# A change to a kernel

A Trainium2 kernel in raw Bass for eight cores. Each change is traced through the code before it is run; then its result is given, and at the end why.

## The inputs

From the reference program:

~~~python
kernel_name = 'mk_seq_postln_d1_jaxref_1024_578cf6'
def setup_inputs(seed: int = 0):
    np.random.seed(seed)
    _w = jnp.asarray
    def _L0_attn_setup():
        import jax, jax.numpy as jnp
        import numpy as np
        import math
        BATCH, L, D_IN, N_STATE, D_OUT = (16, 2048, 1024, 1024, 1024)
        INIT_SCALE = 0.5
        CLAMP = 1000000.0
        LN_EPS = 1e-05
        key = jax.random.key(seed)
        ku, ka, kb, kc = jax.random.split(key, 4)
        u = jax.random.normal(ku, (BATCH, L, D_IN), dtype=jnp.float32)
        A_diag = jax.random.normal(ka, (N_STATE,), dtype=jnp.float32) * 0.1
        Bmat = jax.random.normal(kb, (N_STATE, D_IN), dtype=jnp.float32) * (INIT_SCALE / math.sqrt(D_IN))
        Cmat = jax.random.normal(kc, (D_OUT, N_STATE), dtype=jnp.float32) * (INIT_SCALE / math.sqrt(D_IN))
        Dmat = jnp.zeros((D_OUT, D_IN), dtype=jnp.float32)
        h0 = jnp.zeros((N_STATE,), dtype=jnp.float32)
        ln_gamma = jnp.ones((D_OUT,), dtype=jnp.float32)
        ln_beta = jnp.zeros((D_OUT,), dtype=jnp.float32)
        return {'u': u, 'A_diag': A_diag, 'Bmat': Bmat, 'Cmat': Cmat, 'Dmat': Dmat, 'h0': h0, 'ln_gamma': ln_gamma, 'ln_beta': ln_beta}
    _L0_attn_in = _L0_attn_setup()
    def _L0_ffn_setup():
        import jax, jax.numpy as jnp
        import numpy as np
        B, T, H = (2, 2048, 1024)
        I = 4096
        HEADS = 4
        RET = 128
        NUM_EXPERTS = 4096
        NUM_KEYS = 64
        K = 8
        key = jax.random.key(seed)
        ks = jax.random.split(key, 7)
        return {'hidden_states': jax.random.normal(ks[0], (B, T, H), jnp.float32), 'W_up': jax.random.normal(ks[1], (I, H), jnp.float32) * 0.02, 'W_down': jax.random.normal(ks[2], (H, I), jnp.float32) * 0.02, 'W_q': jax.random.normal(ks[3], (HEADS * RET, H), jnp.float32) * 0.02, 'keys': jax.random.normal(ks[4], (HEADS, NUM_KEYS, 2, RET // 2), jnp.float32) * 0.02, 'down_embed': jax.random.normal(ks[5], (NUM_EXPERTS, H), jnp.float32) * 0.02, 'up_embed': jax.random.normal(ks[6], (NUM_EXPERTS, H), jnp.float32) * 0.02}
    _L0_ffn_in = _L0_ffn_setup()
    _d = {
        "L0_attn_u": _L0_attn_in["u"],
        "L0_attn_A_diag": _L0_attn_in["A_diag"],
        "L0_attn_Bmat": _L0_attn_in["Bmat"],
        "L0_attn_Cmat": _L0_attn_in["Cmat"],
        "L0_attn_Dmat": _L0_attn_in["Dmat"],
        "L0_attn_h0": _L0_attn_in["h0"],
        "L0_attn_ln_gamma": _L0_attn_in["ln_gamma"],
        "L0_attn_ln_beta": _L0_attn_in["ln_beta"],
        "L0_ffn_W_up": _L0_ffn_in["W_up"],
        "L0_ffn_W_down": _L0_ffn_in["W_down"],
        "L0_ffn_W_q": _L0_ffn_in["W_q"],
        "L0_ffn_keys": _L0_ffn_in["keys"],
        "L0_ffn_down_embed": _L0_ffn_in["down_embed"],
        "L0_ffn_up_embed": _L0_ffn_in["up_embed"],
    }
    _x0 = _d["L0_attn_u"]
    _d["L0_attn_u"] = jax.random.normal(jax.random.fold_in(jax.random.key(seed), 1), (4, 4096, 1024), dtype=_x0.dtype)
    del _x0
    return _d
~~~

## The kernel

This version passes the check below. Parts that the changes do not touch are left out, as marked.

~~~python
import numpy as np
from contextlib import ExitStack
import concourse.bass as bass
import concourse.mybir as mybir
from concourse.bass_utils import run_bass_kernel_spmd
F32 = mybir.dt.float32
BF16 = mybir.dt.bfloat16
U16 = mybir.dt.uint16
AF = mybir.ActivationFunctionType
ALU = mybir.AluOpType
AX = mybir.AxisListType
D = 1024
T = 2048
CH = 512
NCH = T // CH
NT = T // 128
KC = D // 128
E = 4096
HEADS = 4
NR = 4
NCY = NR * NCH
EPS = 1e-5
CLAMP = 1e6
XS = 60000.0
LN_XS = float(np.log(60000.0))
LN_TOP = float(np.log(65000.0))
# ... lines 27 to 34 stand in the diff
    afmv = dt("afmv", [128, KC], F32, "ExternalInput")
# ... lines 36 to 50 stand in the diff
    xy_h = dt("xy_h", [NT, 128, 1024], U16, "Internal")
    ctx = ExitStack()
    sb = lambda n, s, d_: ctx.enter_context(nc.sbuf_tensor(n, s, d_))
    sem = lambda n: ctx.enter_context(nc.semaphore(n))
    arena = sb("arena", [128, 205 * 512], BF16)
    def at(kb, cols, d_):
        size = 4 if d_ == F32 else 2
        lo = int(kb * 512)
        ap = arena[:, lo:lo + cols * size // 2]
        return ap if d_ == BF16 else ap.bitcast(d_)
    acc = [at(4 * i, D, F32) for i in range(NT)]
    wg, wu, wd, we = (at(64 + 16 * i, KC * D, BF16) for i in range(4))
# ... lines 63 to 69 stand in the diff
    utk = at(176, D, F32)
    wk = at(180, KC * 512, BF16)
    x1b = [at(188 + 2 * i, D, BF16) for i in range(2)]
    stage = [at(192 + 2 * i, D, BF16) for i in range(2)]
    ex = at(196, 800, F32)
    cand = at(199.25, 256, F32)
    mx8 = at(200.25, 64, F32)
    r8 = at(200.5, 32, F32)
    dm4 = at(200.75, 4, F32)
    den4 = at(200.8125, 4, F32)
    rden = at(200.875, 4, F32)
# ... lines 81 to 92 stand in the diff
    spa = sb("spa", [128, KC], F32)
    selv_sb = sb("selv_sb", [128, 1], F32)
    id_b = sb("id_b", [128, 128], BF16)
# ... lines 96 to 102 stand in the diff
    pre_bank = [ps[0], ps[1], ps[2], ps[3]]
    s_vec, s_gb, s_id, s_wq, s_keys = sem("s_vec"), sem("s_gb"), sem("s_id"), sem("s_wq"), sem("s_keys")
    s_bmt = [sem("s_bmt%d" % i) for i in range(4)]
    s_cmt, s_dmt = sem("s_cmt"), sem("s_dmt")
    s_uT = [sem("s_uT0"), sem("s_uT1")]
    s_utk, s_softplus = sem("s_utk"), sem("s_softplus")
    s_bu, s_scan, s_carry, s_init2 = sem("s_bu"), sem("s_scan"), sem("s_carry"), sem("s_init2")
    s_fold, s_wk = sem("s_fold"), sem("s_wk")
    s_y, s_gelu, s_sq, s_ln, s_x1b, s_x1 = (sem("s_y"), sem("s_gelu"), sem("s_sq"), sem("s_ln"),
                                            sem("s_x1b"), sem("s_x1"))
    s_tr, s_trev, s_sims, s_c1, s_ex, s_x2, s_c2 = (sem("s_tr"), sem("s_trev"), sem("s_sims"), sem("s_c1"),
                                                    sem("s_ex"), sem("s_x2"), sem("s_c2"))
    s_x1st = [sem("s_x1st0"), sem("s_x1st1")]
    s_xyst = sem("s_xyst")
    s_wg = [sem("s_wg0"), sem("s_wg1")]
    s_wu = [sem("s_wu0"), sem("s_wu1")]
    s_wd = [sem("s_wd0"), sem("s_wd1")]
    s_we = [sem("s_we0"), sem("s_we1")]
# ... lines 121 to 124 left out
    s_mask, s_arg, s_silu, s_pair, s_stok, s_str, s_sT = (sem("s_mask"), sem("s_arg"), sem("s_silu"), sem("s_pair"),
                                                          sem("s_stok"), sem("s_str"), sem("s_sT"))
# ... lines 127 to 134 stand in the diff
    def out_order(n):
        if n in (3, 7, 11):
# ... lines 137 to 143 left out
    def sync_all(sp):
        for dst, src in ((a_fm[:], afmv), (h0_fm[:], h0fm), (h02_fm[:], h0v2), (selv_sb[:], selv)):
            sp.dma_start(dst, src).then_inc(s_vec, 16)
# ... lines 147 to 179 stand in the diff
                    sp.wait_ge(s_arg, q - 2)
                    load_xy(sp, q)
    def store_x1t(sp, i):
        sp.wait_ge(s_trev, i + 1)
        sp.dma_start(x1t_h[i], stage[i % 2]).then_inc(s_x1st[i % 2], 16)
    def store_xy(sp, i):
        sp.wait_ge(s_c2, 3 * (i + 1))
        sp.wait_ge(s_x2, i + 1)
        sp.dma_start(xy_h[i], xyo).then_inc(s_xyst, 16)
    def load_x1T(sp, n):
        c = n % NCH
        sp.dma_start(x1T[n % 2].rearrange("p (t c) -> p t c", t=4),
                     x1t_h[4 * c:4 * c + 4].rearrange("t p c -> p t c")).then_inc(s_x1T[n % 2], 16)
    def load_xy(sp, q):
        if q < NT:
            sp.wait_ge(s_xyst, 16 * (q + 1))
# ... lines 196 to 213 stand in the diff
        for j in range(1, 4):
            load_bmt(g, j)
        load_uT(g, 1)
# ... lines 217 to 233 stand in the diff
            if i in (3, 7):
                g.wait_ge(s_y, i + 1)
# ... lines 236 to 267 stand in the diff
        g.wait_ge(s_sq, i + 1)
        g.tensor_scalar(s[:, 3:4], s[:, 0:1], s[:, 1:2], 1.0 / D, ALU.add, ALU.mult).then_inc(s_small, 1)
        g.wait_ge(s_small, b + 1)
        g.tensor_scalar(s[:, 4:5], s[:, 3:4], s[:, 3:4], s[:, 2:3], ALU.mult, ALU.subtract).then_inc(s_small, 1)
        g.wait_ge(s_small, b + 2)
        g.tensor_scalar(s[:, 4:5], s[:, 4:5], -1.0, EPS, ALU.mult, ALU.add).then_inc(s_small, 1)
        g.wait_ge(s_small, b + 3)
        g.tensor_tensor(s[:, 5:6], s[:, 4:5], mhalf[:], ALU.pow).then_inc(s_small, 1)
        g.wait_ge(s_ls, 2 * (i + 1))
        g.tensor_scalar(s[:, 12:13], s[:, 10:11], 1.0 / D, None, ALU.mult).then_inc(s_small, 1)
        g.wait_ge(s_small, b + 5)
        g.tensor_scalar(s[:, 13:14], s[:, 12:13], s[:, 12:13], s[:, 11:12], ALU.mult, ALU.subtract).then_inc(s_small, 1)
        g.wait_ge(s_small, b + 6)
        g.tensor_scalar(s[:, 13:14], s[:, 13:14], -1.0, EPS, ALU.mult, ALU.add).then_inc(s_small, 1)
        g.wait_ge(s_small, b + 7)
        g.tensor_tensor(s[:, 6:7], s[:, 13:14], mhalf[:], ALU.pow).then_inc(s_small, 1)
        g.wait_ge(s_small, b + 8)
# ... lines 285 to 291 stand in the diff
        g.tensor_scalar(s[:, 13:14], s[:, 12:13], s[:, 12:13], s[:, 11:12], ALU.mult, ALU.subtract).then_inc(s_small2, 1)
        g.wait_ge(s_small2, b + 2)
        g.tensor_scalar(s[:, 13:14], s[:, 13:14], -1.0, EPS, ALU.mult, ALU.add).then_inc(s_small2, 1)
        g.wait_ge(s_small2, b + 3)
        g.tensor_tensor(s[:, 6:7], s[:, 13:14], mhalf[:], ALU.pow).then_inc(s_small2, 1)
        g.wait_ge(s_small2, b + 4)
        g.tensor_scalar(s[:, 7:8], s[:, 12:13], s[:, 6:7], -1.0, ALU.mult, ALU.mult).then_inc(s_small2, 1)
    def pe_bu(t, g, n, bank):
        if n == 0:
            t.wait_ge(s_uT[g % 2], 16 * (g // 2 + 1))
# ... lines 302 to 308 stand in the diff
        t.wait_ge(s_scan, blk(NCH + c, n) - 2)
        pe_bu(t, NCH + c, n, ps[n % 2])
    def pe_y(t, i):
        c = i // 4
        o = (i % 4) * 128
        if i == 0:
            t.wait_ge(s_dmt, 16)
        for h in range(2):
            bank = ps[2 + 2 * (i % 2) + h]
            if i >= 2:
                t.wait_ge(s_gelu, 2 * (i - 2) + h + 1)
# ... lines 320 to 326 left out
            if i % 4 == 0:
                t.wait_ge(s_scan, blk(NCH + c, KC - 1))
# ... lines 329 to 331 left out
        m.then_inc(s_y, 1)
    def pe_fold(t):
        t.wait_ge(s_wq, 16)
        t.wait_ge(s_keys, 16)
        for kc in range(KC):
            bank = ps[6] if kc % 2 == 0 else ps[5]
            if kc >= 2:
                t.wait_ge(s_wk, kc - 1)
            for jb in range(8):
                m = t.matmul(bank[:, jb * 64:(jb + 1) * 64],
# ... lines 342 to 347 stand in the diff
            t.wait_ge(s_id, 16)
        else:
            t.wait_ge(s_trev, i)
        for k in range(KC):
            m = t.transpose(ptr[:, k * 128:(k + 1) * 128], x1b[i % 2][:, k * 128:(k + 1) * 128], id_b[:])
        m.then_inc(s_tr, 1)
    def pe_sims(t, i):
# ... lines 355 to 364 stand in the diff
        q = 4 * n + tt
        if tt == 0:
            t.wait_ge(s_x1T[n % 2], 16 * (n // 2 + 1))
        for h in range(2):
# ... lines 369 to 371 left out
                t.wait_ge(s_gev, 2 * q + h - 1)
            if tt == 0 and n % NCH == 0:
# ... lines 374 to 380 stand in the diff
            t.wait_ge(s_wu[i // 4], 16 * (n // NCH + 1))
        if n > 0 or i >= 2:
            t.wait_ge(s_h, n * 8 + i - 1)
        else:
# ... lines 385 to 391 stand in the diff
        tt, h = out_order(n)[k]
        idx = n * 8 + k
        bank = ps[4 + idx % 3]
        if k == 0:
            t.wait_ge(s_h, (n + 1) * 8)
        if n % NCH == 0:
            t.wait_ge(s_wd[h], 16 * (n // NCH + 1))
            t.wait_ge(s_we[h], 16 * (n // NCH + 1))
        if idx == 0:
            t.wait_ge(s_gelu, 2 * NT)
            t.wait_ge(s_c1, 6 * NT)
        elif idx >= 3:
# ... lines 404 to 414 stand in the diff
        if q == 0:
            t.wait_ge(s_trev, NT)
        else:
            t.wait_ge(s_sT, q)
        for ec in range(KC):
            m = t.transpose(ptr[:, ec * 128:(ec + 1) * 128], stok[q % 2][:, ec * 128:(ec + 1) * 128], id_b[:])
        m.then_inc(s_str, 1)
    def tensor_all(t):
# ... lines 423 to 428 left out
        for n in range(KC):
            if n == 0:
# ... lines 431 to 456 stand in the diff
        pe_g(t, 1, 1)
        pe_str(t, 0)
# ... lines 459 to 477 left out
        for tt in range(1, 4):
# ... lines 479 to 509 left out
    def act_gelu(sc, i):
        for h in range(2):
            if h == 0:
                sc.wait_ge(s_y, i + 1)
# ... lines 514 to 521 stand in the diff
        sc.wait_ge(s_small, 9 * (i + 1))
        if i >= 2:
            sc.wait_ge(s_tr, i - 1)
        sc.activation(x1b[i % 2], acc[i], AF.Identity, bias=st[i % 2][:, 7:8], scale=st[i % 2][:, 6:7]).then_inc(s_x1b, 1)
# ... lines 526 to 532 stand in the diff
    def act_trev(sc, i):
        sc.wait_ge(s_tr, i + 1)
        if i >= 2:
            sc.wait_ge(s_x1st[i % 2], 16 * (i // 2))
            sc.wait_ge(s_sims, i - 1)
        sc.activation(stage[i % 2], ptr[:], AF.Copy).then_inc(s_trev, 1)
    def act_exp(sc, i):
        sc.wait_ge(s_c1, 6 * (i + 1))
        sc.activation(ex, ex, AF.Exp).then_inc(s_ex, 1)
        sc.wait_ge(s_ex, i + 1)
        if i > 0:
            sc.wait_ge(s_xyst, 16 * i)
        src = ex[:, 0:256].rearrange("p (h i) -> p i h", h=HEADS)
        sc.activation(xyo_x.rearrange("p (i h b) -> p i h b", h=HEADS, b=2),
                      src[:, :, :, None].to_broadcast([128, 64, HEADS, 2]), AF.Copy, scale=XS).then_inc(s_x2, 1)
    def act_gev(sc, n, tt):
        q = 4 * n + tt
        if q >= 6:
            sc.wait_ge(s_arg, q - 5)
        for h in range(2):
            sc.wait_ge(s_g, 2 * q + h + 1)
            sc.activation(gbuf[q % 6][:, h * 512:(h + 1) * 512], ps[h][:], AF.Copy).then_inc(s_gev, 1)
    def act_silu(sc, q):
        sc.wait_ge(s_arg, q + 1)
        sc.activation(mw[q % 2], mw[q % 2], AF.Silu, scale=1.0 / XS).then_inc(s_silu, 1)
    def act_h(sc, n, i):
        sc.wait_ge(s_up, n * 8 + i + 1)
        sc.activation(hs[:, i * CH:(i + 1) * CH], ps[2 + i % 2][:], AF.Silu).then_inc(s_h, 1)
    def act_sT(sc, q):
        sc.wait_ge(s_str, q + 1)
        if q >= 6:
            sc.wait_ge(s_outp, out_after(q - 6))
        elif q == 0:
            sc.wait_ge(s_x1st[0], 16 * 8)
            sc.wait_ge(s_x1st[1], 16 * 8)
# ... lines 568 to 585 stand in the diff
        sc.wait_ge(s_softplus, 2)
        sc.activation(spa[:], spa[:], AF.Ln).then_inc(s_softplus, 1)
        for i in range(NT):
            act_gelu(sc, i)
            if i == 0:
                for kc in range(KC):
# ... lines 592 to 621 stand in the diff
        act_sT(sc, 1)
        act_silu(sc, 2)
        act_gev(sc, 1, 3)
        act_sT(sc, 2)
        act_silu(sc, 3)
# ... lines 627 to 643 left out
        for i in range(8):
            act_h(sc, 2, i)
            if i == 1:
                act_sT(sc, 8)
            if i == 2:
                act_silu(sc, 9)
            if i == 5:
                act_sT(sc, 9)
# ... lines 652 to 660 stand in the diff
        done = 4 * ((n - 1) % NCH)
        last = n - 1 >= (NR - 1) * NCH
        act_gev(sc, n, 0)
        if n == 3:
            act_silu(sc, q - 2)
        act_gev(sc, n, 1)
        act_sT(sc, q - 2)
        act_gev(sc, n, 2)
        act_gev(sc, n, 3)
# ... lines 670 to 688 stand in the diff
            if i == 1:
# ... lines 690 to 700 stand in the diff
        if g == 0:
            initial = h0_fm[:, n:n + 1]
        elif g == NCH:
# ... lines 704 to 708 left out
        v.tensor_tensor_scan(dst, a_fm[:, n:n + 1].to_broadcast([128, CH]), bank[:], initial,
                             ALU.mult, ALU.add).then_inc(s_scan, 1)
        v.wait_ge(s_scan, k)
        v.tensor_copy(carry[:, n:n + 1], dst[:, CH - 1:CH]).then_inc(s_carry, 1)
# ... lines 713 to 716 left out
    def dve_norm(v, i):
        b = 4 * i
        s = st[i % 2]
        z = acc[i]
        v.wait_ge(s_small, 9 * i + 4)
        if i == 0:
            v.wait_ge(s_gb, 32)
        v.scalar_tensor_tensor(z, z, s[:, 3:4], gam, ALU.subtract, ALU.mult).then_inc(s_ln, 1)
        v.wait_ge(s_ln, b + 1)
        v.scalar_tensor_tensor(z, z, s[:, 5:6], bet, ALU.mult, ALU.add).then_inc(s_ln, 1)
        v.wait_ge(s_ln, b + 2)
        v.tensor_scalar(z, z, -CLAMP, CLAMP, ALU.max, ALU.min).then_inc(s_ln, 1)
        v.wait_ge(s_ln, b + 3)
        v.wait_ge(s_utk, 16 * (i + 1))
# ... lines 731 to 736 stand in the diff
        mxy = mx8[:, 32:64].rearrange("p (h a) -> p h a", h=HEADS)
        r8v = r8.rearrange("p (h a) -> p h a", h=HEADS)
        v.wait_ge(s_sims, i + 1)
        for jb in range(8):
            m = v.max(out=mx8[:, jb * 8:(jb + 1) * 8], in_=psim[:, jb * 64:(jb + 1) * 64])
        m.then_inc(s_c1, 1)
        v.wait_ge(s_c1, b + 1)
        v.tensor_tensor(cand.rearrange("p (h a b) -> p h a b", h=HEADS, a=8),
                        mxx[:, :, :, None].to_broadcast([128, HEADS, 8, 8]),
                        mxy[:, :, None, :].to_broadcast([128, HEADS, 8, 8]), ALU.add).then_inc(s_c1, 1)
        v.wait_ge(s_c1, b + 2)
        for h in range(HEADS):
            m = v.max(out=r8[:, h * 8:(h + 1) * 8], in_=cand[:, h * 64:(h + 1) * 64])
        m.then_inc(s_c1, 1)
        v.wait_ge(s_c1, b + 3)
        if i > 0:
            v.wait_ge(s_x2, i)
        v.scalar_tensor_tensor(dm4, r8v[:, :, 7], LN_XS, mxx[:, :, 0], ALU.add, ALU.subtract).then_inc(s_c1, 1)
        v.tensor_tensor(ex[:, 768:800].rearrange("p (h a) -> p h a", h=HEADS), r8v,
                        r8v[:, :, 0:1].to_broadcast([128, HEADS, 8]), ALU.subtract)
        v.tensor_tensor(ex[:, 0:256].rearrange("p (h j) -> p h j", h=HEADS), sx,
                        mxx[:, :, 0:1].to_broadcast([128, HEADS, 64]), ALU.subtract)
        v.tensor_tensor(ex[:, 256:512].rearrange("p (h j) -> p h j", h=HEADS), sy,
                        mxy[:, :, 0:1].to_broadcast([128, HEADS, 64]), ALU.subtract)
        v.wait_ge(s_c1, b + 4)
        v.tensor_tensor(ex[:, 512:768].rearrange("p (h j) -> p h j", h=HEADS),
                        dm4[:, :, None].to_broadcast([128, HEADS, 64]), sy, ALU.subtract).then_inc(s_c1, 1)
        v.wait_ge(s_c1, b + 5)
        v.tensor_scalar(ex[:, 512:768], ex[:, 512:768], LN_TOP, None, ALU.min).then_inc(s_c1, 1)
    def dve_c2(v, i):
        b = 3 * i
        v.wait_ge(s_ex, i + 1)
        v.reduce_sum(den4, ex[:, 768:800].rearrange("p (h a) -> p h a", h=HEADS), axis=AX.X).then_inc(s_c2, 1)
        if i > 0:
            v.wait_ge(s_xyst, 16 * i)
        v.tensor_scalar(xyo_t, ex[:, 512:768], -1.5, 0.0, ALU.add, ALU.max)
        v.wait_ge(s_c2, b + 1)
        v.reciprocal(rden, den4).then_inc(s_c2, 1)
        v.wait_ge(s_c2, b + 2)
        v.tensor_tensor(xyo_y.rearrange("p (h j) -> p h j", h=HEADS),
                        ex[:, 256:512].rearrange("p (h j) -> p h j", h=HEADS),
                        rden[:, :, None].to_broadcast([128, HEADS, 64]), ALU.mult).then_inc(s_c2, 1)
# ... lines 779 to 796 left out
    def dve_second(v, n, tt):
# ... lines 798 to 801 left out
        v.tensor_tensor(m3, m3, y[:, None, :].to_broadcast([128, 16, 256]), ALU.mult).then_inc(s_mask, 1)
    def dve_arg(v, n, tt):
# ... lines 804 to 808 left out
        v.tensor_tensor(m4, m4, g3[:, :, None, :].to_broadcast([128, 16, HEADS, 64]), ALU.mult).then_inc(s_arg, 1)
    def dve_sum(v, q):
        m3 = mw[q % 2].rearrange("p (i k) -> p i k", k=256)
        v.wait_ge(s_silu, q + 1)
        v.tensor_tensor(m3[:, :, 0:128], m3[:, :, 0:128], m3[:, :, 128:256], ALU.add).then_inc(s_pair, 1)
        if q >= 2:
            v.wait_ge(s_str, q - 1)
        v.wait_ge(s_pair, q + 1)
        v.tensor_tensor(stok[q % 2].rearrange("p (i j) -> p i j", j=64), m3[:, :, 0:64], m3[:, :, 64:128],
                        ALU.add).then_inc(s_stok, 1)
    def dve_acc(v, n, k):
        tt, h = out_order(n)[k]
        idx = n * 8 + k
        a = acc[4 * (n % NCH) + tt][:, h * 512:(h + 1) * 512]
        v.wait_ge(s_outp, idx + 1)
        if n < NCH:
            v.wait_ge(s_x1, NT)
        else:
            v.wait_ge(s_acc, (n - NCH + 1) * 8)
        v.tensor_tensor(a, a, ps[4 + idx % 3][:], ALU.add).then_inc(s_acc, 1)
        if n == NCY - 1 and h == 1:
            dve_stats2(v, n, tt)
# ... lines 831 to 848 stand in the diff
        v.wait_ge(s_softplus, 3)
        v.tensor_scalar(a_fm[:], spa[:], -1.0, None, ALU.mult).then_inc(s_softplus, 1)
        v.wait_ge(s_softplus, 4)
        for g in range(NCH):
            for n in range(KC):
                dve_scan(v, g, n, xs[1][:, 0:CH], pre_bank[n % 4])
        v.wait_ge(s_carry, blk(NCH - 1, KC - 1))
        for n in range(KC):
            m = v.scalar_tensor_tensor(init2[:, n:n + 1], carry[:, n:n + 1], selv_sb[:, 0:1],
                                       h02_fm[:, n:n + 1], ALU.mult, ALU.add)
        m.then_inc(s_init2, 1)
        v.wait_ge(s_init2, 1)
        for n in range(KC):
            dve_own_scan(v, 0, n)
# ... lines 863 to 880 stand in the diff
        dve_gates(v, 1, 1, 0, (6, 7))
        dve_gates(v, 1, 2, None, ())
        dve_gates(v, 1, 3, 1, (0, 1))
        dve_gates(v, 2, 0, 1, (2, 3, 4, 5))
        dve_gates(v, 2, 1, 1, (6, 7))
# ... lines 886 to 895 left out
    def dve_gates(v, n, tt, n_out, ks):
        q = 4 * n + tt
        ks = list(ks)
        late = len(ks) == 2
        dve_select(v, n, tt)
        if len(ks) == 4:
            dve_acc(v, n_out, ks[0])
        dve_first(v, n, tt)
        if q > 0:
            dve_sum(v, q - 1)
        if len(ks) == 4:
            dve_acc(v, n_out, ks[1])
        dve_second(v, n, tt)
        if ks:
            dve_acc(v, n_out, ks[0] if late else ks[2])
        dve_arg(v, n, tt)
        if ks:
            dve_acc(v, n_out, ks[1] if late else ks[3])
# ... lines 914 to 920 left out
def shard_inputs(inputs):
    f32 = lambda x: np.ascontiguousarray(np.asarray(x, dtype=np.float32))
    u = f32(inputs["L0_attn_u"])
    Bm = f32(inputs["L0_attn_Bmat"])
    Cm = f32(inputs["L0_attn_Cmat"])
    Dm = f32(inputs["L0_attn_Dmat"])
# ... lines 927 to 930 left out
    Wup = f32(inputs["L0_ffn_W_up"])
    Wdn = f32(inputs["L0_ffn_W_down"])
    Wq = f32(inputs["L0_ffn_W_q"])
    keys = f32(inputs["L0_ffn_keys"])
    de = f32(inputs["L0_ffn_down_embed"])
    ue = f32(inputs["L0_ffn_up_embed"])
    fm = lambda v: np.ascontiguousarray(v.reshape(KC, 128).T)
    kp = np.zeros((128, 512), np.float32)
    for p in range(2):
        for h in range(HEADS):
# ... lines 941 to 964 stand in the diff
    return in_maps
def kernel(**inputs):
# ... lines 967 to 971 left out
    for c in range(8):
        b, half = c // 2, c % 2
        out[b, half * T:(half + 1) * T] = np.asarray(res.results[c]["out"])
    return out
~~~

## The check

Each version is built for the chip and then run in the instruction-level simulator with its race detector on. The run must end, and the outputs must be finite and agree with the reference within bounds. A version can fail by a data race, a semaphore race, a deadlock, NaN or inf, wrong values, a read of memory that it has not written, or a refusal by the build. The simulator fills memory that was never written with NaN and refuses most reads of bytes that still belong to an earlier tile.

## Change 1, to the kernel above

~~~diff
--- before.py
+++ after.py
@@ -27,8 +27,8 @@
 def build_nc():
     nc = bass.Bass("TRN2", target_bir_lowering=False, dynamic_dma_scratch_size=16384)
     dt = lambda n, s, d_, k: nc.dram_tensor(n, s, d_, kind=k).ap()
-    u_own = dt("u_own", [D, T], F32, "ExternalInput")
-    u_pre = dt("u_pre", [D, T], F32, "ExternalInput")
+    u_own = dt("u_own", [NCH, 128, KC * CH], F32, "ExternalInput")
+    u_pre = dt("u_pre", [NCH, 128, KC * CH], F32, "ExternalInput")
     u_tok = dt("u_tok", [T, D], F32, "ExternalInput")
     selv = dt("selv", [128, 1], F32, "ExternalInput")
     h0v2 = dt("h0v2", [128, KC], F32, "ExternalInput")
@@ -36,15 +36,15 @@
     h0fm = dt("h0fm", [128, KC], F32, "ExternalInput")
     grow = dt("grow", [1, D], F32, "ExternalInput")
     brow = dt("brow", [1, D], F32, "ExternalInput")
-    bmt = dt("bmt", [D, D], F32, "ExternalInput")
-    cmt = dt("cmt", [D, D], F32, "ExternalInput")
-    dmt = dt("dmt", [D, D], F32, "ExternalInput")
-    wq = dt("wq", [512, D], F32, "ExternalInput")
+    bmt = dt("bmt", [4, 128, KC * 256], F32, "ExternalInput")
+    cmt = dt("cmt", [128, KC * D], F32, "ExternalInput")
+    dmt = dt("dmt", [128, KC * D], F32, "ExternalInput")
+    wq = dt("wq", [128, 4 * D], F32, "ExternalInput")
     keyspad = dt("keyspad", [128, 512], F32, "ExternalInput")
-    det = dt("det", [D, E], F32, "ExternalInput")
-    uem = dt("uem", [E, D], F32, "ExternalInput")
-    wupt = dt("wupt", [D, E], F32, "ExternalInput")
-    wdnt = dt("wdnt", [E, D], F32, "ExternalInput")
+    det = dt("det", [2 * NR, 128, KC * 512], F32, "ExternalInput")
+    uem = dt("uem", [2 * NR, 128, KC * 512], F32, "ExternalInput")
+    wupt = dt("wupt", [2 * NR, 128, KC * 512], F32, "ExternalInput")
+    wdnt = dt("wdnt", [2 * NR, 128, KC * 512], F32, "ExternalInput")
     identm = dt("identm", [128, 128], F32, "ExternalInput")
     out_h = dt("out", [T, D], F32, "ExternalOutput")
     x1t_h = dt("x1t_h", [NT, 128, D], BF16, "Internal")
@@ -63,7 +63,7 @@
     bmt_s, cmt_s, dmt_s = wu, wd, we
     wq_s = at(56, 4 * D, BF16)
     keys_s = at(52, 512, BF16)
-    x1T = [at(128, 4 * D, BF16), at(194, 4 * D, BF16)]
+    x1T = [at(128, 4 * D, BF16), at(154, 4 * D, BF16)]
     uT = [at(136 + 8 * i, KC * CH, BF16) for i in range(2)]
     xs = [at(152 + 8 * i, KC * CH, BF16) for i in range(2)]
     gam, bet = at(168, D, F32), at(172, D, F32)
@@ -81,12 +81,14 @@
     xyo = at(201, 1024, U16)
     junk = at(203, D, BF16)
     xyo_x, xyo_y, xyo_t = xyo[:, 0:512], xyo[:, 512:768].bitcast(BF16), xyo[:, 768:1024]
+    bn2 = [at(200 + i / 16, 12, F32) for i in range(2)]
     xy = [at(136 + 2 * i, 1024, U16) for i in range(3)]
     gbuf = [at(142 + 2 * i, 1024, BF16) for i in range(6)]
-    mw = [at(154 + 8 * i, 4096, BF16) for i in range(2)]
-    hs = at(170, KC * CH, BF16)
-    stok = [at(178 + 2 * i, 1024, BF16) for i in range(2)]
-    sT = [at(182 + 2 * i, 1024, BF16) for i in range(6)]
+    mw = [at(162 + 8 * i, 4096, BF16) for i in range(2)]
+    hs = at(178, KC * CH, BF16)
+    stok = [at(203 - 2 * i, 1024, BF16) for i in range(2)]
+    sT = [at(186 + 2 * i, 1024, BF16) for i in range(6)]
+    junk2 = at(198, 1024, BF16)
     a_fm = sb("a_fm", [128, KC], F32)
     h0_fm = sb("h0_fm", [128, KC], F32)
     h02_fm = sb("h02_fm", [128, KC], F32)
@@ -96,7 +98,8 @@
     mhalf = sb("mhalf", [128, 1], F32)
     carry = sb("carry", [128, KC], F32)
     init2 = sb("init2", [128, KC], F32)
-    st = [sb("st%d" % i, [128, 32], F32) for i in range(2)]
+    st = [sb("st%d" % i, [128, 16], F32) for i in range(2)]
+    st2 = [sb("st2%d" % i, [128, 16], F32) for i in range(4)]
     ps = [ctx.enter_context(nc.psum_tensor("ps%d" % i, [128, 512], F32)) for i in range(7)]
     ptr = ctx.enter_context(nc.psum_tensor("ptr", [128, 1024], BF16))
     psim = ps[6]
@@ -127,8 +130,7 @@
     s_ln2, s_fin, s_out = sem("s_ln2"), sem("s_fin"), sem("s_out")
     s_mhalf, s_small, s_ls, s_root2, s_ls2, s_small2 = (sem("s_mhalf"), sem("s_small"), sem("s_ls"), sem("s_root2"),
                                                         sem("s_ls2"), sem("s_small2"))
-    kview = lambda ap: ap.rearrange("(k p) c -> p k c", p=128)
-    half = lambda w, h: w.rearrange("p (k c) -> p k c", k=KC)[:, :, h * 512:(h + 1) * 512]
+    half = lambda w, h: w[:, h * KC * 512:(h + 1) * KC * 512]
     blk = lambda g, n: g * KC + n + 1
     def next_blocks(i):
         return range(*((0, 0), (0, 3), (3, 6), (6, 8))[i % 4]) if i // 4 + 1 < NCH else ()
@@ -147,33 +149,34 @@
         sp.wait_ge(s_bu, blk(1, KC - 1))
         sp.dma_start(gam, grow.to_broadcast([128, D])).then_inc(s_gb, 16)
         sp.dma_start(bet, brow.to_broadcast([128, D])).then_inc(s_gb, 16)
-        for i in range(NT + 3):
-            if i < NT:
-                if i > 0:
-                    sp.wait_ge(s_ln, 4 * i)
-                sp.dma_start(utk, u_tok[i * 128:(i + 1) * 128, :]).then_inc(s_utk, 16)
-            if 0 <= i - 2 < NT:
-                store_x1t(sp, i - 2)
-            if i == 6:
+        for i in range(NT):
+            if i > 0:
+                sp.wait_ge(s_ln, 4 * i)
+            sp.dma_start(utk, u_tok[i * 128:(i + 1) * 128, :]).then_inc(s_utk, 16)
+            if i >= 3:
+                store_x1t(sp, i - 3)
+            if i == 8:
                 sp.wait_ge(s_x1st[0], 32)
                 sp.wait_ge(s_x1st[1], 32)
                 load_x1T(sp, 0)
-            if i == 13:
+            if i >= 5:
+                store_xy(sp, i - 5)
+            if i == 14:
                 sp.wait_ge(s_y, 12)
                 load_xy(sp, 0)
                 load_xy(sp, 1)
                 load_xy(sp, 2)
-            if i >= 3:
-                store_xy(sp, i - 3)
+        sp.wait_ge(s_y, NT)
+        load_x1T(sp, 1)
+        for i in range(NT - 5, NT):
+            if i >= NT - 3:
+                store_x1t(sp, i)
+            store_xy(sp, i)
         for n in range(NCY):
             if n + 1 < NCY:
-                if n == 0:
-                    sp.wait_ge(s_xyst, 16 * NT)
-                    sp.wait_ge(s_x1st[0], 16 * 8)
-                    sp.wait_ge(s_x1st[1], 16 * 8)
-                else:
+                if n > 0:
                     sp.wait_ge(s_up, n * 8)
-                load_x1T(sp, n + 1)
+                    load_x1T(sp, n + 1)
             for t in range(4):
                 q = 4 * n + t + 3
                 if q < 4 * NCY:
@@ -196,18 +199,11 @@
         sp.dma_start(xy[q % 3], xy_h[(q // 4 % NCH) * 4 + q % 4]).then_inc(s_xy[q % 3], 16)
     def load_uT(g, i):
         u = u_pre if i < NCH else u_own
-        c = i % NCH
-        g.dma_start(uT[i % 2].rearrange("p (k t) -> p k t", k=KC),
-                    kview(u[:, c * CH:(c + 1) * CH])).then_inc(s_uT[i % 2], 16)
+        g.dma_start(uT[i % 2], u[i % NCH]).then_inc(s_uT[i % 2], 16)
     def load_bmt(g, j):
-        g.dma_start(bmt_s.rearrange("p (k c) -> p k c", k=KC)[:, :, j * 256:(j + 1) * 256],
-                    kview(bmt[:, j * 256:(j + 1) * 256])).then_inc(s_bmt[j], 16)
-    def load_cols(g, dst, src, r, sems):
-        for h in range(2):
-            lo = r * 1024 + h * 512
-            g.dma_start(half(dst, h), kview(src[:, lo:lo + 512])).then_inc(sems[h], 16)
-    def load_rows(g, dst, src, r, h, sems):
-        g.dma_start(half(dst, h), kview(src[r * 1024:(r + 1) * 1024, h * 512:(h + 1) * 512])).then_inc(sems[h], 16)
+        g.dma_start(bmt_s[:, j * KC * 256:(j + 1) * KC * 256], bmt[j]).then_inc(s_bmt[j], 16)
+    def load_half(g, dst, src, r, h, sems):
+        g.dma_start(half(dst, h), src[2 * r + h]).then_inc(sems[h], 16)
     def pool_all(g):
         load_bmt(g, 0)
         load_uT(g, 0)
@@ -217,17 +213,18 @@
         g.dma_start(id_b[:], identm).then_inc(s_id, 16)
         g.wait_ge(s_bu, blk(0, KC - 1))
         load_uT(g, 2)
-        g.dma_start(dmt_s.rearrange("p (k c) -> p k c", k=KC), kview(dmt)).then_inc(s_dmt, 16)
+        g.dma_start(dmt_s, dmt).then_inc(s_dmt, 16)
         g.wait_ge(s_bu, blk(1, KC - 1))
         load_uT(g, 3)
-        g.dma_start(cmt_s.rearrange("p (k c) -> p k c", k=KC), kview(cmt)).then_inc(s_cmt, 16)
+        g.dma_start(cmt_s, cmt).then_inc(s_cmt, 16)
         g.wait_ge(s_bu, blk(2, KC - 1))
         load_uT(g, 4)
-        g.dma_start(wq_s.rearrange("p (k c) -> p k c", k=4), kview(wq)).then_inc(s_wq, 16)
+        g.dma_start(wq_s, wq).then_inc(s_wq, 16)
         g.dma_start(keys_s, keyspad).then_inc(s_keys, 16)
         g.wait_ge(s_bu, blk(3, KC - 1))
         load_uT(g, 5)
-        load_cols(g, wg, det, 0, s_wg)
+        for h in range(2):
+            load_half(g, wg, det, 0, h, s_wg)
         g.memset(mhalf[:], -0.5).then_inc(s_mhalf, 1)
         g.wait_ge(s_mhalf, 1)
         for i in range(NT):
@@ -236,32 +233,40 @@
                 load_uT(g, 6 + i // 4)
             if i == 12:
                 g.wait_ge(s_bu, blk(7, KC - 1))
-                load_cols(g, wu, wupt, 0, s_wu)
+                for h in range(2):
+                    load_half(g, wu, wupt, 0, h, s_wu)
             pool_small(g, i)
         g.wait_ge(s_y, NT)
         for h in range(2):
-            load_rows(g, wd, wdnt, 0, h, s_wd)
-            load_rows(g, we, uem, 0, h, s_we)
+            load_half(g, wd, wdnt, 0, h, s_wd)
+            load_half(g, we, uem, 0, h, s_we)
         for r in range(1, NR):
             n = r * NCH
             g.wait_ge(s_g, n * 8)
-            load_cols(g, wg, det, r, s_wg)
+            for h in range(2):
+                load_half(g, wg, det, r, h, s_wg)
             g.wait_ge(s_up, n * 8)
-            load_cols(g, wu, wupt, r, s_wu)
+            for h in range(2):
+                load_half(g, wu, wupt, r, h, s_wu)
             for h in range(2):
                 g.wait_ge(s_outp, (n - 1) * 8 + 4 * (h + 1))
-                load_rows(g, wd, wdnt, r, h, s_wd)
-                load_rows(g, we, uem, r, h, s_we)
+                load_half(g, wd, wdnt, r, h, s_wd)
+                load_half(g, we, uem, r, h, s_we)
         for i in range(NT):
             if i < 12:
                 pool_small2(g, i)
             else:
-                s = st[i % 2]
+                s = st2[i % 4]
                 g.wait_ge(s_ln2, 4 * (i - 12) + 3)
-                g.tensor_tensor(s[:, 6:7], s[:, 22:23], mhalf[:], ALU.pow).then_inc(s_root2, 1)
-            g.wait_ge(s_fin, i + 1)
-            g.dma_start(out_h[i * 128:(i + 1) * 128, :], acc[i]).then_inc(s_out, 16)
+                g.tensor_tensor(s[:, 6:7], s[:, 14:15], mhalf[:], ALU.pow).then_inc(s_root2, 1)
+            if i >= 2:
+                store_out(g, i - 2)
+        store_out(g, NT - 2)
+        store_out(g, NT - 1)
         g.wait_ge(s_out, 16 * NT)
+    def store_out(g, i):
+        g.wait_ge(s_fin, i + 1)
+        g.dma_start(out_h[i * 128:(i + 1) * 128, :], acc[i]).then_inc(s_out, 16)
     def pool_small(g, i):
         b = 9 * i
         s = st[i % 2]
@@ -285,7 +290,9 @@
         g.tensor_scalar(s[:, 7:8], s[:, 12:13], s[:, 6:7], -1.0, ALU.mult, ALU.mult).then_inc(s_small, 1)
     def pool_small2(g, i):
         b = 5 * i
-        s = st[i % 2]
+        s = st2[i % 4]
+        if i >= 4:
+            g.wait_ge(s_fin, i - 3)
         g.wait_ge(s_ls2, 2 * (i + 1))
         g.tensor_scalar(s[:, 12:13], s[:, 10:11], 1.0 / D, None, ALU.mult).then_inc(s_small2, 1)
         g.wait_ge(s_small2, b + 1)
@@ -302,7 +309,7 @@
         if g == 0 and n % 2 == 0:
             t.wait_ge(s_bmt[n // 2], 16)
         for kc in range(KC):
-            m = t.matmul(bank[:], bmt_s[:, kc * D + n * 128: kc * D + (n + 1) * 128],
+            m = t.matmul(bank[:], bmt_s[:, (n // 2) * KC * 256 + kc * 256 + (n % 2) * 128:][:, 0:128],
                          uT[g % 2][:, kc * CH:(kc + 1) * CH], start=(kc == 0), stop=(kc == KC - 1))
         m.then_inc(s_bu, 1)
     def pe_own_bu(t, c, n):
@@ -342,6 +349,7 @@
                              wq_s[:, (jb // 2) * D + kc * 128:(jb // 2) * D + (kc + 1) * 128],
                              keys_s[:, jb * 64:(jb + 1) * 64], start=True, stop=True)
             m.then_inc(s_fold, 1)
+    sim_bank = lambda i: ps[{NT - 3: 4, NT - 2: 5}.get(i, 6)]
     def pe_tr(t, i):
         t.wait_ge(s_x1b, i + 1)
         if i == 0:
@@ -355,10 +363,14 @@
         t.wait_ge(s_trev, i + 1)
         if i == 0:
             t.wait_ge(s_wk, KC)
+        elif i in (NT - 3, NT - 2):
+            t.wait_ge(s_gelu, 2 * NT)
+        elif i == NT - 1:
+            t.wait_ge(s_c1, 6 * (NT - 3))
         else:
             t.wait_ge(s_c1, 6 * i)
         for kc in range(KC):
-            m = t.matmul(psim[:], stage[i % 2][:, kc * 128:(kc + 1) * 128], wk[:, kc * 512:(kc + 1) * 512],
+            m = t.matmul(sim_bank(i)[:], stage[i % 2][:, kc * 128:(kc + 1) * 128], wk[:, kc * 512:(kc + 1) * 512],
                          start=(kc == 0), stop=(kc == KC - 1))
         m.then_inc(s_sims, 1)
     def pe_g(t, n, tt):
@@ -374,7 +386,7 @@
                 t.wait_ge(s_wg[h], 16 * (n // NCH + 1))
             for kc in range(KC):
                 m = t.matmul(ps[h][:], x1T[n % 2][:, tt * D + kc * 128: tt * D + (kc + 1) * 128],
-                             wg[:, kc * D + h * 512: kc * D + (h + 1) * 512], start=(kc == 0), stop=(kc == KC - 1))
+                             half(wg, h)[:, kc * 512:(kc + 1) * 512], start=(kc == 0), stop=(kc == KC - 1))
             m.then_inc(s_g, 1)
     def pe_up(t, n, i):
         if n % NCH == 0 and i % 4 == 0:
@@ -385,7 +397,7 @@
             t.wait_ge(s_gelu, 2 * (NT - 2) + i + 1)
         rhs = x1T[n % 2].rearrange("p (t k c) -> p k t c", t=4, k=KC)
         for kc in range(KC):
-            m = t.matmul(ps[2 + i % 2][:], wu[:, kc * D + i * 128: kc * D + (i + 1) * 128], rhs[:, kc],
+            m = t.matmul(ps[2 + i % 2][:], half(wu, i // 4)[:, kc * 512 + (i % 4) * 128: kc * 512 + (i % 4 + 1) * 128], rhs[:, kc],
                          start=(kc == 0), stop=(kc == KC - 1))
         m.then_inc(s_up, 1)
     def pe_out(t, n, k):
@@ -404,11 +416,11 @@
             t.wait_ge(s_acc, idx - 2)
         for ic in range(KC):
             t.matmul(bank[:], hs[:, ic * CH + tt * 128: ic * CH + (tt + 1) * 128],
-                     wd[:, ic * D + h * 512: ic * D + (h + 1) * 512], start=(ic == 0), stop=False)
+                     half(wd, h)[:, ic * 512:(ic + 1) * 512], start=(ic == 0), stop=False)
         t.wait_ge(s_sT, 4 * n + tt + 1)
         for ec in range(KC):
             m = t.matmul(bank[:], sT[(4 * n + tt) % 6][:, ec * 128:(ec + 1) * 128],
-                         we[:, ec * D + h * 512: ec * D + (h + 1) * 512], start=False, stop=(ec == KC - 1))
+                         half(we, h)[:, ec * 512:(ec + 1) * 512], start=False, stop=(ec == KC - 1))
         m.then_inc(s_outp, 1)
     def pe_str(t, q):
         t.wait_ge(s_stok, q + 1)
@@ -431,26 +443,27 @@
                 t.wait_ge(s_scan, blk(NCH - 1, KC - 1))
             pe_own_bu(t, 0, n)
         for i in range(NT):
-            if i >= 2:
-                pe_tr(t, i - 2)
             pe_y(t, i)
             for n in next_blocks(i):
                 pe_own_bu(t, i // 4 + 1, n)
             if i == 0:
                 pe_fold(t)
+            if i >= 3:
+                pe_sims(t, i - 3)
             if i >= 2:
-                pe_sims(t, i - 2)
+                pe_tr(t, i - 2)
         pe_g(t, 0, 0)
         pe_tr(t, NT - 2)
+        pe_sims(t, NT - 3)
         pe_g(t, 0, 1)
         pe_sims(t, NT - 2)
         pe_g(t, 0, 2)
         pe_g(t, 0, 3)
         pe_up(t, 0, 0)
+        pe_tr(t, NT - 1)
         pe_up(t, 0, 1)
-        pe_tr(t, NT - 1)
+        pe_sims(t, NT - 1)
         pe_up(t, 0, 2)
-        pe_sims(t, NT - 1)
         for i in range(3, 8):
             pe_up(t, 0, i)
         pe_g(t, 1, 0)
@@ -514,8 +527,8 @@
             sc.activation(acc[i][:, h * 512:(h + 1) * 512], ps[2 + 2 * (i % 2) + h][:], AF.Gelu,
                           accum_out=st[i % 2][:, h:h + 1]).then_inc(s_gelu, 1)
         sc.wait_ge(s_gelu, 2 * i + 2)
-        if i > 0:
-            sc.wait_ge(s_ls, 2 * i)
+        if i >= 2:
+            sc.wait_ge(s_ls, 2 * (i - 1))
         sc.activation(junk, acc[i], AF.Square, scale=1.0 / 32.0,
                       accum_out=st[i % 2][:, 2:3]).then_inc(s_sq, 1)
     def act_norm(sc, i):
@@ -526,7 +539,7 @@
         sc.activation(acc[i], acc[i], AF.Identity, bias=st[i % 2][:, 7:8], scale=st[i % 2][:, 6:7]).then_inc(s_x1, 1)
     def act_stat(sc, i):
         sc.wait_ge(s_ln, 4 * (i + 1))
-        sc.wait_ge(s_sq, i + 1)
+        sc.wait_ge(s_sq, min(i + 2, NT))
         sc.activation(junk, acc[i], AF.Identity, accum_out=st[i % 2][:, 10:11]).then_inc(s_ls, 1)
         sc.wait_ge(s_ls, 2 * i + 1)
         sc.activation(junk, acc[i], AF.Square, scale=1.0 / 32.0, accum_out=st[i % 2][:, 11:12]).then_inc(s_ls, 1)
@@ -568,18 +581,20 @@
         sc.activation(sT[q % 6], ptr[:], AF.Copy).then_inc(s_sT, 1)
     def act_stat2(sc, n, tt):
         i = 4 * (n % NCH) + tt
+        s = st2[tt]
         sc.wait_ge(s_acc, n * 8 + 2 * tt + 2)
         if i > 0:
             sc.wait_ge(s_ls2, 2 * i)
-        sc.activation(junk, acc[i], AF.Identity, accum_out=st[i % 2][:, 10:11]).then_inc(s_ls2, 1)
+        sc.activation(junk2, acc[i], AF.Identity, accum_out=s[:, 10:11]).then_inc(s_ls2, 1)
         sc.wait_ge(s_ls2, 2 * i + 1)
-        sc.activation(junk, acc[i], AF.Square, scale=1.0 / 32.0, accum_out=st[i % 2][:, 11:12]).then_inc(s_ls2, 1)
+        sc.activation(junk2, acc[i], AF.Square, scale=1.0 / 32.0, accum_out=s[:, 11:12]).then_inc(s_ls2, 1)
     def act_fin(sc, i):
+        s = st2[i % 4]
         if i < 12:
             sc.wait_ge(s_small2, 5 * (i + 1))
         else:
             sc.wait_ge(s_ln2, 4 * (i - 12 + 1))
-        sc.activation(acc[i], acc[i], AF.Identity, bias=st[i % 2][:, 7:8], scale=st[i % 2][:, 6:7]).then_inc(s_fin, 1)
+        sc.activation(acc[i], acc[i], AF.Identity, bias=s[:, 7:8], scale=s[:, 6:7]).then_inc(s_fin, 1)
     def scalar_all(sc):
         sc.wait_ge(s_vec, 64)
         sc.activation(spa[:], a_fm[:], AF.Exp).then_inc(s_softplus, 1)
@@ -592,30 +607,36 @@
                     sc.wait_ge(s_fold, kc + 1)
                     sc.activation(wk[:, kc * 512:(kc + 1) * 512], (ps[6] if kc % 2 == 0 else ps[5])[:],
                                   AF.Copy).then_inc(s_wk, 1)
-            if i == NT - 1:
-                act_gev(sc, 0, 0)
-            if i >= 3:
-                act_exp(sc, i - 3)
+            if i >= 1:
+                act_stat(sc, i - 1)
+            if i >= 4:
+                act_exp(sc, i - 4)
             if i >= 1:
                 act_norm(sc, i - 1)
-                act_trev(sc, i - 1)
-            if i == NT - 1:
-                act_gev(sc, 0, 1)
-            act_stat(sc, i)
+            if i >= 2:
+                act_trev(sc, i - 2)
+        act_gev(sc, 0, 0)
+        act_stat(sc, NT - 1)
+        act_trev(sc, NT - 2)
+        act_gev(sc, 0, 1)
+        act_exp(sc, NT - 4)
+        act_norm(sc, NT - 1)
         act_gev(sc, 0, 2)
         act_exp(sc, NT - 3)
-        act_norm(sc, NT - 1)
         act_gev(sc, 0, 3)
         act_trev(sc, NT - 1)
+        sc.wait_ge(s_sims, NT)
         act_h(sc, 0, 0)
         act_h(sc, 0, 1)
         act_exp(sc, NT - 2)
-        for i in range(2, 8):
+        for i in range(2, 6):
             act_h(sc, 0, i)
-        act_silu(sc, 0)
         act_exp(sc, NT - 1)
+        act_h(sc, 0, 6)
+        act_h(sc, 0, 7)
         act_gev(sc, 1, 0)
         act_gev(sc, 1, 1)
+        act_silu(sc, 0)
         act_sT(sc, 0)
         act_silu(sc, 1)
         act_gev(sc, 1, 2)
@@ -652,9 +673,10 @@
         for n in range(3, NCY):
             act_cycle(sc, n)
         act_sT(sc, 4 * NCY - 2)
+        act_fin(sc, NT - 6)
+        act_sT(sc, 4 * NCY - 1)
+        act_fin(sc, NT - 5)
         for tt in range(4):
-            if tt == 1:
-                act_sT(sc, 4 * NCY - 1)
             act_fin(sc, NT - 4 + tt)
     def act_cycle(sc, n):
         q = 4 * n
@@ -670,19 +692,21 @@
         if n == 3:
             act_silu(sc, q - 1)
         act_silu(sc, q)
+        if last and done > 0:
+            act_fin(sc, done - 2)
         act_sT(sc, q - 1)
         if last:
             act_stat2(sc, n - 1, 0)
         act_silu(sc, q + 1)
+        if last and done > 0:
+            act_fin(sc, done - 1)
         if last:
-            act_fin(sc, done)
             act_stat2(sc, n - 1, 1)
             act_stat2(sc, n - 1, 2)
-            act_fin(sc, done + 1)
         if n > 3:
             act_silu(sc, q + 2)
         if last:
-            act_fin(sc, done + 2)
+            act_fin(sc, done)
             act_stat2(sc, n - 1, 3)
         for i in range(8):
             act_h(sc, n, i)
@@ -690,11 +714,14 @@
                 act_sT(sc, q)
             if i == 3 and n == 3:
                 act_silu(sc, q + 2)
-            if i == 3 and last:
-                act_fin(sc, done + 3)
             if i == 5:
                 act_sT(sc, q + 1)
-        act_silu(sc, q + 3)
+                if last:
+                    act_fin(sc, done + 1)
+                if n > 3:
+                    act_silu(sc, q + 3)
+        if n == 3:
+            act_silu(sc, q + 3)
     def dve_scan(v, g, n, dst, bank):
         k = blk(g, n)
         v.wait_ge(s_bu, k)
@@ -731,6 +758,7 @@
         v.tensor_tensor(z, z, utk, ALU.add).then_inc(s_ln, 1)
     def dve_c1(v, i):
         b = 6 * i
+        psim = sim_bank(i)
         sx = psim[:, 0:256].rearrange("p (h j) -> p h j", h=HEADS)
         sy = psim[:, 256:512].rearrange("p (h j) -> p h j", h=HEADS)
         mxx = mx8[:, 0:32].rearrange("p (h a) -> p h a", h=HEADS)
@@ -831,18 +859,17 @@
     def dve_stats2(v, n, tt):
         i = 4 * (n % NCH) + tt
         b = 4 * tt
-        s = st[i % 2]
+        s = st2[tt]
         v.wait_ge(s_acc, n * 8 + 2 * tt + 2)
-        if i >= 2:
-            v.wait_ge(s_fin, i - 1)
-        v.bn_stats(s[:, 8:14], acc[i][:, 0:512])
-        v.bn_stats(s[:, 14:20], acc[i][:, 512:1024]).then_inc(s_ln2, 1)
+        v.wait_ge(s_fin, i - 3)
+        v.bn_stats(bn2[tt % 2][:, 0:6], acc[i][:, 0:512])
+        v.bn_stats(bn2[tt % 2][:, 6:12], acc[i][:, 512:1024]).then_inc(s_ln2, 1)
         v.wait_ge(s_ln2, b + 1)
-        v.bn_aggr(s[:, 20:22], s[:, 8:20].rearrange("p (a b) -> p a b", a=2)).then_inc(s_ln2, 1)
+        v.bn_aggr(s[:, 12:14], bn2[tt % 2].rearrange("p (a b) -> p a b", a=2)).then_inc(s_ln2, 1)
         v.wait_ge(s_ln2, b + 2)
-        v.tensor_scalar(s[:, 22:23], s[:, 21:22], EPS, None, ALU.add).then_inc(s_ln2, 1)
+        v.tensor_scalar(s[:, 14:15], s[:, 13:14], EPS, None, ALU.add).then_inc(s_ln2, 1)
         v.wait_ge(s_root2, tt + 1)
-        v.tensor_scalar(s[:, 7:8], s[:, 20:21], s[:, 6:7], -1.0, ALU.mult, ALU.mult).then_inc(s_ln2, 1)
+        v.tensor_scalar(s[:, 7:8], s[:, 12:13], s[:, 6:7], -1.0, ALU.mult, ALU.mult).then_inc(s_ln2, 1)
     def vector_all(v):
         v.wait_ge(s_softplus, 1)
         v.tensor_scalar(spa[:], spa[:], 1.0, None, ALU.add).then_inc(s_softplus, 1)
@@ -863,18 +890,20 @@
         for i in range(NT):
             for n in next_blocks(i):
                 dve_own_scan(v, i // 4 + 1, n)
+            dve_norm(v, i)
+            if i >= 4:
+                dve_c2(v, i - 4)
             if i >= 3:
-                dve_c2(v, i - 3)
-            if i >= 2:
-                dve_c1(v, i - 2)
-            dve_norm(v, i)
+                dve_c1(v, i - 3)
+        dve_c2(v, NT - 4)
+        dve_c1(v, NT - 3)
         dve_c2(v, NT - 3)
         dve_c1(v, NT - 2)
-        dve_gates(v, 0, 0, None, ())
         dve_c2(v, NT - 2)
         dve_c1(v, NT - 1)
+        dve_gates(v, 0, 0, None, ())
+        dve_c2(v, NT - 1)
         dve_gates(v, 0, 1, None, ())
-        dve_c2(v, NT - 1)
         dve_gates(v, 0, 2, 0, (0, 1))
         dve_gates(v, 0, 3, 0, (2, 3))
         dve_gates(v, 1, 0, 0, (4, 5))
@@ -941,24 +970,29 @@
             jb = p * 4 + h
             base = (h % 2) * 64
             kp[base:base + 64, jb * 64:(jb + 1) * 64] = keys[h, :, p, :].T
+    def by_parts(w, cols):
+        k = w.shape[0] // 128
+        return np.ascontiguousarray(w.reshape(k, 128, -1, cols).transpose(2, 1, 0, 3).reshape(-1, 128, k * cols))
+    def by_ranges(w):
+        return np.concatenate([by_parts(w[r * 1024:(r + 1) * 1024], 512) for r in range(NR)])
     shared = {
-        "bmt": np.ascontiguousarray(Bm.T), "cmt": np.ascontiguousarray(Cm.T),
-        "dmt": np.ascontiguousarray(Dm.T), "wq": Wq,
-        "keyspad": kp, "det": np.ascontiguousarray(de.T), "uem": ue,
-        "wupt": np.ascontiguousarray(Wup.T), "wdnt": np.ascontiguousarray(Wdn.T),
+        "bmt": by_parts(Bm.T, 256), "cmt": by_parts(Cm.T, D)[0], "dmt": by_parts(Dm.T, D)[0],
+        "wq": by_parts(Wq, D)[0], "keyspad": kp,
+        "det": by_parts(de.T, 512), "wupt": by_parts(Wup.T, 512),
+        "uem": by_ranges(ue), "wdnt": by_ranges(Wdn.T),
         "identm": np.eye(128, dtype=np.float32),
         "afmv": fm(A), "h0fm": fm(h0),
         "grow": np.ascontiguousarray(gam.reshape(1, D)), "brow": np.ascontiguousarray(bet.reshape(1, D)),
     }
-    zeros_dt = np.zeros((D, T), np.float32)
+    zeros_u = np.zeros((NCH, 128, KC * CH), np.float32)
     zkc = np.zeros((128, KC), np.float32)
     in_maps = []
     for c in range(8):
         b, half = c // 2, c % 2
         m = dict(shared)
         m["u_tok"] = np.ascontiguousarray(u[b, half * T:(half + 1) * T])
-        m["u_own"] = np.ascontiguousarray(m["u_tok"].T)
-        m["u_pre"] = np.ascontiguousarray(u[b, :T].T) if half else zeros_dt
+        m["u_own"] = by_parts(m["u_tok"].T, CH)
+        m["u_pre"] = by_parts(u[b, :T].T, CH) if half else zeros_u
         m["selv"] = np.full((128, 1), float(half), np.float32)
         m["h0v2"] = zkc if half else fm(h0)
         in_maps.append(m)
~~~

### Trace

1. Hunks in order.
 - Weights and inputs become partition-major DRAM tensors.
 - `x1T[1]` moves 194→154. `mw` moves to 162/170, `hs` to 178, `stok` to 203 and 201, `sT` to 186. `bn2` and `junk2` are new, and `st2` is split off.
 - `kview` goes and `half` becomes contiguous.
 - SP: new store and load order; `load_x1T(sp, 1)` moves behind `s_y`; the waits `s_xyst, 16 * NT` and `s_x1st 16 * 8` go.
 - Pool: `load_half`, `store_out` delayed by two, `st2` guards.
 - PE: new weight indices, `sim_bank` (ps4/ps5/ps6), reordered `pe_tr`/`pe_sims`.
 - ACT: `act_stat` one tile later, `act_exp` four behind, new `s_sims, NT` wait, moved `act_fin`.
 - DVE: reordered c1/c2, `bn2` statistics.
 - Host: `by_parts`, `by_ranges`.

2. Do layouts and indices agree? `by_parts(Bm.T, 256)` gives [4,128,8*256], block j holding k-major 256 columns. For n=3, `(n // 2) * KC * 256 + kc * 256 + (n % 2) * 128` picks block 1, columns 128..255, which are original columns 384..511. `wu` at i=5 uses half 1, offset kc*512+128: column 640. `by_ranges` yields index 2r+h, as `src[2 * r + h]` expects. `wq` becomes [128, 4*1024], matching `(jb // 2) * D`. The values agree.

3. `load_x1T(sp, 1)` writes 154-162 KiB, over `xs[0]` 152-160 and `xs[1]` 160-168. `sp.wait_ge(s_y, NT)` puts all PE reads of them behind it. It reads `x1t_h` tiles 4..7; were those stores awaited? `store_x1t(12)` at i=15 waits `s_trev` 13. `act_trev(8)` and `act_trev(9)` wait 64 on `s_x1st[0]` and `s_x1st[1]`, which covers tiles 0..7. That chain holds without the removed wait.

4. Tiles 12..15 are read by `load_x1T(3)` at n=2 after `s_up` 16. Those ups need `act_h` of cycle 1, issued behind `act_sT(0)`, which waits 128 on both `s_x1st`. Ordered.

5. Does the xy path still order DRAM? `load_xy(q)` waits `16 * (q + 1)` for q<16. Only one store is in flight: `act_exp` and `dve_c2` wait `16 * i` before rewriting `xyo`. For q≥16 the SP has already passed the wait for 256 at q=15. DRAM is safe.

6. Pipeline deadlock? At i=5, ACT does gelu(5), stat(4) (`s_sq` 6, already issued), exp(1), norm(4), trev(3). trev(3) needs tr(3), in PE trip 5 after y(5) and sims(2), and sims(2) needs trev(2) from ACT trip 4. exp(1) needs c1(1), in DVE trip 4, and `s_xyst` 16 from `store_xy(0)`, in SP trip 5 behind `s_ln` 20 and trev(2). No cycle. At the tail, sims(13) waits `s_gelu` 32, already issued by ACT; c1(15) waits sims(15), after tr(15) and norm(15); `act_h(0, 0)` then waits `s_sims` 16. It advances.

7. PSUM: sims(13) uses ps4 and sims(14) ps5 after `s_gelu` 32, so gelu reads are finished. sims(15) reuses ps6 after `s_c1` 78, so c1(12) is done. `pe_out` idx 0 waits `s_c1` 96. No conflict.

8. `junk` is rewritten by Square(i) after `s_ls, 2 * (i - 1)`, and by stat(i) after `s_sq, min(i + 2, NT)`. Closed.

9. New aliases. `hs` 178-186 lies on `utk` and `wk`: `s_sims` 16 covers the wk reads, and `act_stat(15)`'s `s_ln` wait covers utk. `sT[0..4]` lie on wk, x1b and stage; `act_sT(0)` waits both `s_x1st` at 128, and sims are done. `sT[5]` 196-198 lies on `ex`: `s_str` 6 follows `s_stok` 6, behind c2(15) on DVE. Closed.

10. `stok[0]` at 203 lies on `junk`, last written by stat(15). `pool_small(15)` and norm(15) wait for `s_ls` 32 long before `s_silu` 1. Closed.

11. `stok[1]` at 201-203 is exactly `xyo`. Its last reader is the DMA of `store_xy(15)`: `sp.dma_start(xy_h[i], xyo).then_inc(s_xyst, 16)`, which raises `s_xyst` to 256. The first write to `stok[1]` is `dve_sum(1)`, inside `dve_gates(v, 0, 2, ...)`. What makes it wait for 256?
 - Its printed waits are `s_silu` 2 and `s_pair` 2; the `s_str` wait starts at q=2.
 - c2(15) precedes gates(0,1) on DVE and waits only `s_xyst` 240. The store is issued after c2(15) finishes, so DVE order gives nothing about that read's end.

12. Through ACT? `act_silu(1)` follows `act_exp(15)`, which waits 240, and `act_sT(0)`, which waits `s_x1st`. Neither carries 256. Through SP? `load_xy(2)` was issued at i=14, and `load_xy(3)` waits only `s_xyst` 64 and feeds q=3. Through PE? `pe_g(1, 0)` waits `s_x1T[1]`, but that load is now issued before `store_xy(11)`; in the old code it followed `s_xyst, 16 * NT`. The first SP wait for 256 is `load_xy(15)`. `dve_select` and `dve_first` are partly left out, but their unchanged lines belonged to a layout where stok sat at 178-182. The Trainium skill says, on DMA, that only the full completion increment shows a transfer has finished; queue position is no substitute. The read and the write are therefore unordered on the printed lines.

13. The rest: `st2[i % 4]` reuse is guarded by `s_fin, i - 3`; `bn2` and `junk2` sit on cand and ex, dead by then. `store_out` waits `s_fin, i + 1`. Nothing else opens.

14. Values, banks and progress appear sound. The expected failure is the DVE write of `stok[1]` against the DMA's read of `xyo`, since the removed `s_xyst, 16 * NT` wait left that reuse unguarded. The likely outcome is a report of a data race at `dve_sum(1)`; a wait in the unprinted lines is the remaining doubt.

Verdict before the run: it fails with a data race (chance of passing: 22 in 100).

### Result

The version failed with a data race.

~~~text
RaceCondition: Single-core race (core 0)
WRITE(arena) without proper synchronization with prior op READ(arena) that updates s_xyst to 256, but this WRITE only waited on s_xyst >= 240. The prior op is SDMA packets on HWDGE queue of SP (qSPDynamicHW) engines 0,1,2,3,4,5,6,7,8,9,10,11,12,13,14,15 (#58 on engine 0).
Prior Instruction I-175 :  SP DMACopy out=[dt.uint16@xy_h_set+1966080:[[1024, 128], [1, 1024]]] in=[dt.uint16@arena_set+102912:[[104960, 128], [1, 1024]]] queue=qSPDynamicHW mode=Copy oob_is_err=True cce_op=AluOpType.bypass single_packet=False ant_dge_precooked=True  update:S[s_xyst]+=16
Current Instruction I-10198 : DVE TensorTensor out=[dt.bfloat16@arena_set+102912:[[104960, 128], [1, 1024]]] in=[dt.bfloat16@arena_set+87040:[[104960, 128], [256, 16], [1, 64]], dt.bfloat16@arena_set+87104:[[104960, 128], [256, 16], [1, 64]]] op=AluOpType.add  update:S[s_stok]++1
~~~

## Trying a fix

Step 11 found it: 102912 = 201 * 512 is `xyo`, read by SP's `store_xy(15)`, and also `stok[1]`, written by DVE's `dve_sum(1)`. The store's update reaches 256; the write is covered only to 240. The repair needs 256 before that first write.

~~~diff
--- before.py
+++ after.py
@@ -842,4 +842,6 @@
         if q >= 2:
             v.wait_ge(s_str, q - 1)
+        if q == 1:
+            v.wait_ge(s_xyst, 16 * NT)
         v.wait_ge(s_pair, q + 1)
         v.tensor_tensor(stok[q % 2].rearrange("p (i j) -> p i j", j=64), m3[:, :, 0:64], m3[:, :, 64:128],
~~~

All sixteen `store_xy` increments give 256, so the wait covers the last read before `stok[1]` is first written; later `stok[1]` writes follow on DVE. It cannot block that store: `dve_c2(15)` is already issued, and `act_exp(15)` precedes `act_silu(1)`. `stok[0]` and the other printed aliases have ordering. What remains is a later fault hidden by the first, likeliest in the final `s_fin` waits, whose DVE order is partly left out. Chance of passing: 84 in 100.

The patched version passed the check.

The run confirms that waiting for 256 before `dve_sum(1)` writes `stok[1]` closes the race, and no second fault showed in the `s_fin` waits; the patched version was not run on a chip. The patch cures the fault and keeps the new layout. It gives up only the overlap of that add, and the DVE work behind it, with the end of `store_xy(15)`.

## Why change 1 failed

The rule is the one step 12 takes from the Trainium skill's DMA page: only the full completion count shows that a transfer has finished. Before the change `stok` sat at 178 and 180 KiB, off `xyo`, so `dve_sum(1)` owed that store no wait. On a chip the store could read overwritten rows into `xy_h[15]`; the hazard is real, though no run shows how often it strikes.

The trace in hindsight. The forecast was right, and by the true cause. Step 11 decided it, and the message confirms the buffers, the counts and the write that it named. Recounting finds one slip, which does not touch the verdict: step 12 calls `dve_select` and `dve_first` partly left out, but no line of either body is printed. The message, which puts the covered count at 240, settles the doubt left over those lines. Step 10's closure of `stok[0]` holds through `s_ls` 32, `s_small` 144 and `s_silu` 1, and the patched version passed with no wait added there. Steps 2, 6 and 7 found values, progress and banks sound, and the patched version, which only adds one wait, agrees.

To carry over. When a change moves a buffer onto bytes that a DMA still reads, find a wait for that DMA's last full count on the path to the first new write, and check which such waits the same change removes.
